# A change to a kernel

A Trainium2 kernel in raw Bass. Each change is traced through the code before it is run; then its result is given, and at the end why.

## The inputs

From the reference program:

~~~python
kernel_name = 'mk_gnn_resnorm_d1_gnn_r8_258065'
_drawn_inputs = setup_inputs
def setup_inputs(seed: int=0):
    np.random.seed(seed)
    _w = jnp.asarray
    def _rec_inputs():
        import jax
        import jax.numpy as jnp
        _gk = jax.random.key(seed)
        x = -0.0003713 + 1 * jax.random.normal(jax.random.fold_in(_gk, 1), (6250, 256), jnp.float32)
        src = jax.random.randint(jax.random.fold_in(_gk, 2), (100000,), 0, 6250, jnp.int32)
        dst = jax.random.randint(jax.random.fold_in(_gk, 3), (100000,), 0, 6250, jnp.int32)
        _o = jnp.argsort(dst, stable=True)
        src = src[_o]
        dst = dst[_o]
        edge_type_5 = jax.random.randint(jax.random.fold_in(_gk, 12), (100000,), 0, 5, jnp.int32)
        return (x, src, dst, edge_type_5)
    x, src, dst, edge_type_5 = _rec_inputs()
    def _L0_gnn_setup():
        import jax, jax.numpy as jnp
        import numpy as np
        N = 6250
        E = 100000
        IN = 256
        HEADS = 4
        OUT = 64
        R = 5
        HD = HEADS * OUT
        key = jax.random.key(seed)
        ks = jax.random.split(key, 10)
        x = jax.random.normal(ks[0], (N, IN), jnp.float32)
        src = jax.random.randint(ks[1], (E,), 0, N, jnp.int32)
        dst = jax.random.randint(ks[2], (E,), 0, N, jnp.int32)
        edge_index = jnp.stack([src, dst])
        edge_type = jax.random.randint(ks[3], (E,), 0, R, jnp.int32)
        wlim = float(np.sqrt(6.0 / (IN + HD)))
        blim = float(1.0 / np.sqrt(IN))
        Wq = jax.random.uniform(ks[4], (R, IN, HD), jnp.float32, -wlim, wlim)
        Wk = jax.random.uniform(ks[5], (R, IN, HD), jnp.float32, -wlim, wlim)
        Wv = jax.random.uniform(ks[6], (R, IN, HD), jnp.float32, -wlim, wlim)
        bq = jax.random.uniform(ks[7], (R, HD), jnp.float32, -blim, blim)
        bk = jax.random.uniform(ks[8], (R, HD), jnp.float32, -blim, blim)
        bv = jax.random.uniform(ks[9], (R, HD), jnp.float32, -blim, blim)
        bias = jnp.zeros((HD,), jnp.float32)
        return {'x': x, 'edge_index': edge_index, 'edge_type': edge_type, 'Wq': Wq, 'bq': bq, 'Wk': Wk, 'bk': bk, 'Wv': Wv, 'bv': bv, 'bias': bias}
    _L0_gnn_all = _L0_gnn_setup()
    _L0_gnn_in = {k: v for k, v in _L0_gnn_all.items() if k in ('Wq', 'bq', 'Wk', 'bk', 'Wv', 'bv', 'bias')}
    del _L0_gnn_all
    return {'x': x, 'src': src, 'dst': dst, 'edge_type_5': edge_type_5, 'L0_gnn_Wq': _L0_gnn_in['Wq'], 'L0_gnn_bq': _L0_gnn_in['bq'], 'L0_gnn_Wk': _L0_gnn_in['Wk'], 'L0_gnn_bk': _L0_gnn_in['bk'], 'L0_gnn_Wv': _L0_gnn_in['Wv'], 'L0_gnn_bv': _L0_gnn_in['bv'], 'L0_gnn_bias': _L0_gnn_in['bias']}
def setup_inputs(seed=0):
    import zlib
    import numpy as np
    out = dict(_drawn_inputs(seed))
    spreads = {'L0_gnn_bias': (0.0, 0.1)}
    factors = {'L0_gnn_bq': 3.653, 'L0_gnn_bk': 8.0}
    for name, (base, spread) in spreads.items():
        noise = np.random.default_rng([zlib.crc32(name.encode()), seed]).standard_normal(out[name].shape)
        drawn = base * np.exp(spread * noise) if base else spread * noise
        out[name] = jnp.asarray(drawn.astype(out[name].dtype))
    for name, factor in factors.items():
        out[name] = (out[name] * factor).astype(out[name].dtype)
    return out
~~~

## The kernel

This version passes the check below. Parts that the changes do not touch are left out, as marked.

~~~python
from contextlib import ExitStack
import concourse.bass as bass
from concourse import mybir
P = 128
def gnn_kernel(nc, x, src, dst, etype, Wq, bq, Wk, bk, Wv, bv, bias, out):
    f32, i32, u16, bf16 = mybir.dt.float32, mybir.dt.int32, mybir.dt.uint16, mybir.dt.bfloat16
    ALU, ACT, AX = mybir.AluOpType, mybir.ActivationFunctionType, mybir.AxisListType
    DVE, SPE, ACTE = mybir.EngineType.DVE, mybir.EngineType.SP, mybir.EngineType.Activation
    N, C = x.shape
    R = Wq.shape[0]
    H = 4
    D = C // H
    E = src.shape[0]
    KC = C // P
    NT = -(-N // P)
    LASTN = N - (NT - 1) * P
    SCALE = float(D) ** -0.5
    EPS = 1e-5
    BIG = 1.0e38
    UNITS = 3 * R
    QC = -(-R // 2)
    NOQ = NT * QC
    NO = NOQ + NT * R
    CH = 2 * C
    SRCS = 8192
    F = 1024
    FH = F // P
    T = 800
    FULL = E // T
    assert FULL * T == E and T + NT <= F and 96 < FULL <= P
    DUM = NT
    PAD = 1.9999998807907104
    HI = 8192
    DUMMY = R * SRCS
    G = 32
    NCK = -(-(E + P * NT) // (P * G))
    TT = NCK * G
    USED = -(-(E + P * NT) // P)
    SB = 4
    NSB = TT // SB
    PERC = G // SB
    AHEAD = 12
    LAG = AHEAD + 1
    ACT_TILES = SB - 1
    KL = 5
    KS = 22
    KSTEP = next(k for k in range(1, KS) if k * KL % KS == 1)
    QS = 3
    W = P + 3
    ACCW = P * NT
    N0MAX = P * NT
    assert TT - SB < USED <= TT
    RB = 32
    ROWS = -(-USED // FH)
    BLK = -(-(N * R + ROWS + ROWS * (RB - 1)) // (RB * P))
    NQ = BLK * RB
    EASE = 72
    assert F % RB == 0 and FH * P == F
    kv_tab = nc.dram_tensor("kv_tab", (R * N, 2 * C), f32).ap()
    q_tab = nc.dram_tensor("q_tab", (N * R, C), f32).ap()
    q_seg = nc.dram_tensor("q_seg", (NQ * P, C), f32).ap()
    seg_tab = nc.dram_tensor("seg_tab", (P * F // RB, RB), i32).ap()
    rel_tab = nc.dram_tensor("rel_tab", (P, F), bf16).ap()
    base_tab = nc.dram_tensor("base_tab", (P, FH), i32).ap()
# ... lines 65 to 68 left out
    NET = []
    TURNS = []
    cur = 1
    def add_layer(kind, dist):
        nonlocal cur
        NET.append((kind, dist, 0, cur))
        NET.append((kind, dist, 1, cur))
        cur = 1 - cur
# ... lines 77 to 96 left out
    OS = None
    for o in range(NO):
# ... lines 99 to 108 left out
        elif OS is None and pe_at >= sort_at + 100:
            OS = o
    OA = QC * (OS // QC + 1)
    OP = OS - 3
    assert OP not in turn_at and OP > max(turn_at)
    Z = NOQ - 3
    assert OS < OA < NOQ and Z + 15 + NCK + 4 < NO, Z
    ctx = ExitStack()
    with ctx:
        def sb(name, shape, dt=f32):
            return ctx.enter_context(nc.sbuf_tensor(name, shape, dt))
        def sem(name):
            return ctx.enter_context(nc.semaphore(name))
# ... lines 122 to 127 left out
        n0i = sb("n0i", [1, TT], i32)
# ... lines 129 to 131 left out
        XF = sb("XF", [P, NCK, P + 1], bf16)
        PEN = sb("PEN", [P, P + 1], bf16)
# ... lines 134 to 137 left out
        recT = sb("recT", [P, 2, 2, 32])
        acc = sb("acc", [P, 2, N0MAX + P + 1])
        REGION = 34394
        region = sb("region", [P, REGION])
        top = 0
        def cut(words):
            nonlocal top
            top += words
            assert top <= REGION, top
            return region[:, top - words:top]
# ... lines 148 to 150 left out
        XS = 4
        x_sb = cut(XS * C).rearrange("p (s c) -> p s c", s=XS)
        stage_q = cut(2 * R * C).rearrange("p (s w) -> p s w", s=2)
        PQ = 13
# ... lines 155 to 178 left out
        XT = bits_i.rearrange("p k n -> p (k n)").bitcast(f32)[:, 0:TT + 1]
# ... lines 180 to 182 left out
        rel_b, base_i = pqf[:, 2 * F:2 * F + F // 2].bitcast(bf16), pqf[:, 5 * F // 2:5 * F // 2 + FH].bitcast(i32)
        seg_r, first_r, cum = st0[:, 0:F].bitcast(i32), st0[:, F:2 * F], st1[:, 0:F]
        moved = first_r.bitcast(i32)
        tri, base_l = st0[:, 2 * F:2 * F + P], st0[:, 2 * F + P:2 * F + P + FH]
        nblk, b32 = st0[:, 2 * F + 2 * P:2 * F + 2 * P + 1], st0[:, 2 * F + 2 * P + 1:2 * F + 2 * P + 2]
        cmp32 = st0[:, 2 * F + 2 * P + 8:2 * F + 2 * P + 8 + RB]
        below = st0[:, 0:BLK * P].rearrange("p (b n) -> p b n", b=BLK)
        bval, bcnt, bmax = (pqf[:, 3 * F + 16 * u:3 * F + 16 * u + BLK] for u in range(3))
        top = 0
        RING = SB * KS * C
        ring_v = cut(RING + C)
        ring_k = ring_v[:, C:C + RING].rearrange("p (i l c) -> p i l c", i=SB, l=KS)
        ring_row = ring_v
        ring_v = ring_v[:, 0:RING].rearrange("p (i l c) -> p i l c", i=SB, l=KS)
        oneh = cut(2 * SB * W).rearrange("p (s i n) -> p s i n", s=2, i=SB)
        cols = cut(PERC * SB * 6).rearrange("p (s i h r) -> p s i h r", s=PERC, i=SB, h=2)
        sc = cut(2 * H * G).rearrange("p (s h g) -> p s h g", s=2, h=H)
        S_sb = cut(P)
        ends = cut(2 * P).rearrange("p (d n) -> p d n", d=2)
        M_sb, x_ex, D_sb = cut(P), cut(P), cut(P)
        full, d_sb, al = ends, x_ex, S_sb
        alT = cut(H * G).rearrange("p (h g) -> p h g", h=H)
        edge_rows = cut(4 * (P + 1))[0:1]
        rows = edge_rows.rearrange("p (d n) -> p d n", d=4)[:, :, 1:P + 1]
        cfw, cbw = edge_rows[:, 0:P + 1], edge_rows[:, P + 2:2 * P + 3]
        car = cut(2)
        XQ = 8
        late = top
        qring = cut(QS * SB * C).rearrange("p (s i w) -> p s i w", s=QS, i=SB)
        bcr = cut(QS * SB * P // 2).bitcast(bf16).rearrange("p (s w) -> p s w", s=QS)
        oht = cut(2 * SB * P).rearrange("p (s w) -> p s w", s=2)
# ... lines 214 to 230 left out
        sums = ctx.enter_context(nc.psum_tensor("sums", [P, 4, 512], f32))
        bank = [sums[:, i, :] for i in range(4)]
        pairs = ctx.enter_context(nc.psum_tensor("pairs", [P, 2, 512], f32))
        bank += [pairs[:, i, :] for i in range(2)]
        bank += [ctx.enter_context(nc.psum_tensor(f"bank{i}", [P, 512], f32)) for i in (6, 7)]
# ... lines 236 to 268 left out
        s_pay, s_agg, s_acc, s_recc = sem("s_pay"), sem("s_agg"), sem("s_acc"), sem("s_recc")
        s_pay_dve, s_placed, s_cols = sem("s_pay_dve"), sem("s_placed"), sem("s_cols")
# ... lines 271 to 278 left out
            def __init__(self, eng, sem):
                self.eng, self.sem, self.n = eng, sem, 0
            def go(self, ins):
                self.n += 1
                ins.then_inc(self.sem, 1)
            def join(self):
                self.eng.wait_ge(self.sem, self.n)
            def __call__(self, ins):
                self.go(ins)
                self.join()
        def chunk(o):
            if o < NOQ:
                c0 = (o % QC) * CH
                return o // QC, 2 * R * C + c0, min(CH, R * C - c0)
            return (o - NOQ) // R, (o - NOQ) % R * CH, CH
        def wait_evicted(eng, o):
            if o < OA:
                eng.wait_ge(s_evA, o + 1)
            else:
                eng.wait_ge(s_evD, o - OA + 1)
        def gathered(s):
            return 16 * SB * (s // KL + 1) - (16 * (TT - USED) if s == NSB - 1 else 0)
        def spot(s):
            return KSTEP * s % KS
        def piece(s):
            c, k = (s + 1) // PERC - 1, (s + 1) % PERC
            return (c, k) if 0 <= c < NCK else (0, PERC)
        def done_chunks(j):
            done = (j - EASE) * (NO - NOQ) // NQ
            return NOQ - OA + done if done > 0 else 0
        def wait_pq_out(eng):
            for i in range(PQ):
                eng.wait_ge(s_pqout[i], 16 * len(range(i, NQ, PQ)))
        def nodes(t):
            return P if t < NT - 1 else LASTN
        def group(g):
            assert NT % 4 == 1
            k = min(4, NT - 4 * g)
            return (P if 4 * g + k < NT else LASTN), 4 * (g % 2), k
        def parts(t):
            return ((0, P),) if t < NT - 1 else ((0, LASTN // 16 * 16), (LASTN // 16 * 16, LASTN))
        block = ctx.enter_context(nc.Block())
        @block.gpsimd
        def _(pool):
            c = Chain(pool, s_pool)
            def diagonal(t, base, step):
                c(nc.gpsimd.memset(t[:], 0.0))
                c(nc.gpsimd.affine_select(out=t[:], in_=t[:], compare_op=ALU.not_equal, fill=1.0,
                                          base=base, pattern=[[step, P]], channel_multiplier=1))
# ... lines 328 to 357 left out
            for b in range(BLK):
                pool.indirect_dma_start(seg_list[:, b * RB:(b + 1) * RB], None, seg_tab,
                                        bass.IndirectOffsetOnAxis(ap=blk_i[:, b:b + 1], axis=0)).then_inc(s_list, 16)
            pool.wait_ge(s_list, 16 * BLK)
            pool.wait_ge(s_qout[0], 16 * (NT // 2 + 2))
# ... lines 363 to 372 left out
            for s in range(NSB):
                if s >= KS - KL:
                    pool.wait_ge(s_agg, SB * (s - KS + KL + 1))
                if s >= KL:
                    pool.wait_ge(s_mul, 2 * (s - KL + 1))
# ... lines 378 to 392 left out
        def _(sp):
            def load_x(t):
                n = nodes(t)
                sp.dma_start(x_sb[0:n, t % XS, :], x[t * P:t * P + n, :]).then_inc(s_x[t % XS], 16)
# ... lines 397 to 413 left out
            def keep_queries(j):
                sp.wait_ge(s_pq[j % PQ], 16 * (j // PQ + 1))
                sp.dma_start(q_seg_rows[j // RB, j % RB], pq[:, j % PQ, :]).then_inc(s_pqout[j % PQ], 16)
# ... lines 417 to 429 left out
            for s in range(NSB):
# ... lines 431 to 438 left out
                for i in range(SB):
                    sp.dma_start(qring[:, s % QS, i, :], q_seg[bass.ds(at[i], P), :]).then_inc(s_gotq[s % QS], 16)
            sp.wait_ge(s_lift, 2 * NSB)
            sp.dma_start(bias_sb[:], bias.rearrange("(o c) -> o c", o=1).broadcast_to([P, C])).then_inc(s_bias, 16)
            def load_xf(t):
                for lo, hi in parts(t):
                    sp.dma_start(xf[lo:hi, t % XQ, :], x[t * P + lo:t * P + hi, :]).then_inc(s_xf[t % XQ], 16)
# ... lines 446 to 459 left out
        def _(pe):
            pe.wait_ge(s_const, 1)
            def turn_x(t):
                n = nodes(t)
                pe.wait_ge(s_x[t % XS], 16 * (t // XS + 1))
                if t > 0:
                    pe.wait_ge(s_xTc, t)
                for k in range(KC):
                    done = nc.tensor.transpose(bank[4][:, k * P:k * P + n], x_sb[0:n, t % XS, k * P:(k + 1) * P],
                                               ident[0:n, 0:n])
                done.then_inc(s_xT, 1)
            def turn_keys(m):
                entry, kind, b = TURNS[m]
                pe.wait_ge(s_sort, entry)
                if m >= 2 and kind == "toT":
                    pe.wait_ge(s_back, m // 2)
                for half in (1, 0) if kind == "toR" else (0, 1):
                    for f in range(4):
                        fh = 4 * half + f
                        done = nc.tensor.transpose(bank[5 + half][:, f * P:(f + 1) * P],
                                                   keys[b][:, fh * P:(fh + 1) * P], ident[:])
                    done.then_inc(s_turn, 1)
            def prefix():
                pe.wait_ge(s_nblk, 1)
                nc.tensor.matmul(bank[7][:, 0:1], tri[:], nblk[:], start=True, stop=True)
                nc.tensor.matmul(bank[7][:, P:2 * P], nblk[:].broadcast_to([P, P]), tri[:], start=True, stop=True
                                 ).then_inc(s_prefix, 1)
            def cast_rows():
                pe.wait_ge(s_node, 1)
                nc.tensor.matmul(bank[5][:, 0:512], sel0[:], nodef[:, 0:512], start=True, stop=True)
                nc.tensor.matmul(bank[6][:, 0:TT - 512], sel0[:], nodef[:, 512:TT], start=True, stop=True)
                for u, (who, whose, first) in enumerate(((sel0, segp[:, 1:], 0), (selL, segp[:, 1:], G - 1),
                                                         (sel0, nodef, 0), (selL, nodef, G - 1))):
                    done = nc.tensor.matmul(bank[7][:, u * NCK:(u + 1) * NCK], who[:], whose[:, first:TT:G],
                                            start=True, stop=True)
                done.then_inc(s_cast, 1)
            def shift_rows():
                pe.wait_ge(s_castc, 1)
                for b, lo, hi in ((5, 0, 512), (6, 512, TT)):
                    nc.tensor.matmul(bank[b][:, 0:hi - lo], shiftm[:], segp[:, lo + 1:hi + 1], start=True, stop=False)
                    done = nc.tensor.matmul(bank[b][:, 0:hi - lo], wrapm[:], segp[:, lo:hi], start=False, stop=True)
                done.then_inc(s_shift, 1)
            def turn_same(k):
                pe.wait_ge(s_rep, k + 1)
                if k >= 2:
                    pe.wait_ge(s_X, k - 1)
                b = bank[5 + k % 2]
                nc.tensor.transpose(b[:, 0:P], by_head[:, k % 2, :], ident[:])
                nc.tensor.transpose(b[:, P:P + 1], by_head_next[:, k % 2, :], ident[0:1, 0:1]).then_inc(s_XR, 1)
# ... lines 509 to 542 left out
            def turn_rows(c, m):
                pe.wait_ge(s_ends, 2 * c + m + 1)
                for u, col in enumerate((ends[:, 0, P - 1:P], ends[:, 1, 0:1],
                                         anyc[:, c, 2 - 2 * m:3 - 2 * m], anyc[:, c, 3 - 2 * m:4 - 2 * m])):
                    done = nc.tensor.transpose(bank[7][0:1, u * P:(u + 1) * P], col, ident[:])
                done.then_inc(s_rowT, 1)
            def turn_carries(c, m):
                pe.wait_ge(s_cr, 2 * c + m + 1)
                nc.tensor.transpose(bank[7][:, 0:1], cfw[:, 0:P], ident[0:1, 0:1])
                nc.tensor.transpose(bank[7][:, 1:2], cbw[:, 1:P + 1], ident[0:1, 0:1]).then_inc(s_carT, 1)
            def weights_a(s):
                c, k = piece(s)
                if k == 1:
                    turn_rows(c, 0)
                if k == 3:
                    turn_carries(c, 1)
                if k == 4:
                    pe.wait_ge(s_al, c + 1)
                    nc.tensor.transpose(bank[6][:, P:2 * P], al[:], ident[:]).then_inc(s_aT, 1)
            def weights_b(s):
                c, k = piece(s)
                if k == 0:
                    pe.wait_ge(s_sc, s + 1)
                    nc.tensor.transpose(bank[6][:, 0:P], sc[:, c % 2, :, :].rearrange("p h g -> p (h g)"), ident[:]
                                        ).then_inc(s_ST, 1)
                if k == 1:
                    turn_carries(c, 0)
                if k == 2:
                    turn_rows(c, 1)
            def aggregate(q):
                pe.wait_ge(s_oh, q + 1)
                if q > 0:
                    pe.wait_ge(s_cols, q)
                for i in range(SB):
                    if i < ACT_TILES:
                        pe.wait_ge(s_pay, ACT_TILES * q + i + 1)
                    else:
                        pe.wait_ge(s_pay_dve, q + 1)
                    for h in range(2):
                        done = nc.tensor.matmul(bank[i][:, h * W:(h + 1) * W], ring_v[:, i, spot(q), h * P:(h + 1) * P],
                                                oneh[:, q % 2, i, :], start=True, stop=True)
                    done.then_inc(s_agg, 1)
            def lift(s):
                pe.wait_ge(s_gotq[s % QS], 16 * SB * (s // QS + 1))
                pe.wait_ge(s_oht, s + 1)
                for half in range(2):
                    if s > 0:
                        pe.wait_ge(s_mul, 2 * (s - 1) + half + 1)
                    for i in (2 * half, 2 * half + 1):
                        done = nc.tensor.matmul(qk[:, i, :], oht[:, s % 2, i * P:(i + 1) * P], qring[:, s % QS, i, :],
                                                start=True, stop=True)
                    done.then_inc(s_lift, 1)
            pe.wait_ge(s_ready, 1)
            lift(0)
            for s in range(NSB + LAG):
# ... lines 598 to 603 left out
                weights_b(s)
            pe.wait_ge(s_placed, TT)
            pe.wait_ge(s_acc, TT)
            pe.wait_ge(s_recc, NCK)
            for u, t in enumerate((recM, recD, recS)):
                done = nc.tensor.transpose(bank[6][0:64, u * P:(u + 1) * P], t[:].rearrange("p s c -> p (s c)"), ident[:])
# ... lines 610 to 638 left out
        def _(act):
# ... lines 640 to 645 left out
            def copy_xT(t):
                n = nodes(t)
                act.wait_ge(s_xT, t + 1)
                nc.scalar.copy(acc[:, :, t * P:t * P + n],
                               bank[4][:, 0:C].rearrange("p (k n) -> p k n", k=KC)[:, :, 0:n]).then_inc(s_xTc, 1)
            def evict(o):
                t, c0, w = chunk(o)
                n = nodes(t)
                if o < NOQ and o % QC == 0 and t >= 2:
                    act.wait_ge(s_qout[t % 2], 16 * (t // 2))
                if o >= NOQ and (o - NOQ) % R == 0 and t >= 2:
                    act.wait_ge(s_kvout[t % 2], 16 * (t // 2))
                act.wait_ge(s_proj, o + 1)
                to = stage_q[0:n, t % 2, c0 - 2 * R * C:c0 - 2 * R * C + w] if o < NOQ else stage[0:n, t % 2, c0:c0 + w]
                nc.scalar.copy(to, bank[o % 4][0:n, 0:w]).then_inc(s_evA, 1)
            def store_kv(t):
                last = NOQ + R * (t + 1) - 1
                if last - R + 1 < OA:
                    wait_evicted(act, min(last, OA - 1))
                if last >= OA:
                    wait_evicted(act, last)
                for lo, hi in parts(t):
                    act.dma_start(kv_rows[t * P + lo:t * P + hi, :, :],
                                  stage[lo:hi, t % 2, :].rearrange("p (r c) -> p r c", r=R)).then_inc(s_kvout[t % 2], 16)
            def repeat_heads(k):
                act.wait_ge(s_XT, 1)
                if k >= 2:
                    act.wait_ge(s_XR, k - 1)
                nc.scalar.copy(by_head_next[:, k % 2, :].rearrange("p (h g) -> p h g", h=H),
                               XT[0:1, k * G + 1:(k + 1) * G + 1].unsqueeze(1).broadcast_to([1, H, G]))
                nc.scalar.copy(by_head[:, k % 2, :].rearrange("p (h g) -> p h g", h=H),
                               XT[:, k * G:(k + 1) * G].unsqueeze(1).broadcast_to([P, H, G])).then_inc(s_rep, 1)
            copy_xT(0)
            for o in range(NO):
# ... lines 680 to 683 left out
                if o in turn_at and TURNS[turn_at[o]][1] == "toR":
                    m = turn_at[o]
                    act.wait_ge(s_turn, 2 * m + 1)
                    nc.scalar.copy(keys[1 - TURNS[m][2]][:, 512:1024], bank[6][:]).then_inc(s_back, 1)
                if Z + 13 <= o < Z + 13 + NCK:
                    k = o - Z - 13
                    act.wait_ge(s_XR, k + 1)
                    nc.scalar.copy(XF[:, k, :], bank[5 + k % 2][:, 0:P + 1]).then_inc(s_X, 1)
                if Z + 12 <= o < Z + 12 + NCK:
                    repeat_heads(o - Z - 12)
# ... lines 694 to 700 left out
            def move_rows(n):
                act.wait_ge(s_rowT, n)
                nc.scalar.copy(rows[:], bank[7][0:1, :].rearrange("p (d n) -> p d n", d=4)).then_inc(s_row, 1)
            def move_carries(n):
                act.wait_ge(s_carT, n)
                nc.scalar.copy(car[:], bank[7][:, 0:2]).then_inc(s_car, 1)
            def weights_a(s):
                c, k = piece(s)
                if k == 1:
                    move_rows(2 * c + 1)
                if k == 2:
                    act.wait_ge(s_d, c + 1)
                    nc.scalar.activation(x_ex[:], d_sb[:], ACT.Exp, scale=SCALE).then_inc(s_exp, 1)
                    nc.scalar.copy(recM[:, :, c], M_sb[:, 0:P:P - 1])
                if k == 3:
                    move_carries(2 * c + 2)
            def take_weights(s):
                c, k = piece(s)
                if k == 4:
                    act.wait_ge(s_D, c + 1)
                    nc.scalar.copy(recD[:, :, c], D_sb[:, 0:P:P - 1])
                    act.wait_ge(s_aT, c + 1)
                    if c > 0:
                        act.wait_ge(s_pay, ACT_TILES * PERC * c)
                        act.wait_ge(s_pay_dve, PERC * c)
                    nc.scalar.copy(alT[:], bank[6][:, P:2 * P].rearrange("p (h g) -> p h g", h=H)).then_inc(s_alT, 1)
            def weights_b(s):
                c, k = piece(s)
                if k == 0:
                    act.wait_ge(s_ST, c + 1)
                    nc.scalar.copy(S_sb[:], bank[6][:, 0:P]).then_inc(s_S, 1)
                if k == 1:
                    move_carries(2 * c + 1)
                if k == 2:
                    move_rows(2 * c + 2)
            def payload(q, i):
                if i == 0:
                    act.wait_ge(s_alT, q // PERC + 1)
                    act.wait_ge(s_got[q % KL], gathered(q))
                g = SB * (q % PERC) + i
                for h in range(H):
                    done = nc.scalar.activation(ring_v[:, i, spot(q), h * D:(h + 1) * D],
                                                ring_v[:, i, spot(q), h * D:(h + 1) * D], ACT.Copy,
                                                scale=alT[:, h, g:g + 1])
                done.then_inc(s_pay, 1)
            def load_nodes(q):
                _, at = nc.values_load_multi_w_load_instructions(
                    n0i[0:1, q * SB:(q + 1) * SB], engines=[ACTE], min_val=0, max_val=N0MAX,
                    skip_runtime_bounds_check_because="the program limits them")
                return at
            def place_window(q, i, at):
                t = q * SB + i
                act.wait_ge(s_agg, t + 1)
                if t > 0:
                    act.wait_ge(s_placed, t)
                nc.scalar.copy(acc[:, :, bass.ds(at[i] + 1, P)],
                               bank[i][:, 0:2 * W].rearrange("p (h n) -> p h n", h=2)[:, :, 0:P]).then_inc(s_placed, 1)
            act.wait_ge(s_ready, 1)
            at = None
            for s in range(NSB + LAG + 1):
                u, q = s - AHEAD, s - LAG
                pays = 0 <= u < NSB
                if q > 0:
                    place_window(q - 1, 2, at)
                if pays:
                    payload(u, 0)
                if s > 0:
                    weights_b(s - 1)
                if q > 0:
                    place_window(q - 1, 3, at)
                if pays:
                    payload(u, 1)
                weights_a(s)
                if 0 <= q < NSB:
                    at = load_nodes(q)
                    place_window(q, 0, at)
                if pays:
                    payload(u, 2)
                if 0 <= q < NSB:
                    place_window(q, 1, at)
                take_weights(s)
            act.wait_ge(s_r4, 1)
            nc.scalar.activation(w4[0:64, :], d4[0:64, :], ACT.Exp, scale=SCALE).then_inc(s_r5, 1)
            def normalize(t):
                n = nodes(t)
                act.wait_ge(s_norm, t // 4 + 1)
                if t >= 8:
                    act.wait_ge(s_of[t % 8], 16 * (t // 8))
                nc.scalar.activation(of[0:n, t % 8, :], ys[0:n, t % 8, :], ACT.Identity,
                                     bias=shift[0:n, t % 8:t % 8 + 1], scale=rstd[0:n, t % 8:t % 8 + 1]
                                     ).then_inc(s_o, 1)
            for g in range((NT + 3) // 4):
                n, lo, k = group(g)
                act.wait_ge(s_var, 4 * g + k)
                nc.scalar.activation(std[0:n, lo:lo + k], mv[0:n, lo:lo + k, 1], ACT.Sqrt, bias=eps_t[0:n, :]
                                     ).then_inc(s_std, 1)
# ... lines 797 to 799 left out
        def _(dve):
# ... lines 801 to 809 left out
            c.go(nc.vector.memset(recD[:], 1.0))
            c.go(nc.vector.memset(recT[:], 0.0))
            dve.wait_ge(s_const, 1)
            c.go(nc.vector.tensor_scalar(first[:, T:T + DUM, 1], dum_i[:], float(HI), None, ALU.add))
            c(nc.vector.tensor_scalar(part_i[:, 1:2], part_i[:, 0:1], 1, None, ALU.bitwise_and))
            c.go(nc.vector.tensor_scalar(odd[:], part_i[:, 1:2], -2.0, 1.0, ALU.mult, ALU.add))
            c.go(nc.vector.tensor_tensor(signs[:], bits_i[:, 0:7, :], bits_i[:, 1:8, :], ALU.mult))
            c.go(nc.vector.tensor_copy(iota_f[:], iota_i[:]))
            c.go(nc.vector.tensor_copy(part_f[:], part_i[:, 0:1]))
            dve.wait_ge(s_edges, 96)
            c.go(nc.vector.scalar_tensor_tensor(out=first[:, 0:T, 0], in0=typ_i[:], scalar=float(SRCS), in1=src_i[:],
                                                op0=ALU.mult, op1=ALU.add))
            c(nc.vector.tensor_scalar(first[:, 0:T, 1], dst_i[:], float(HI), None, ALU.add))
            c(nc.vector.tensor_scalar(keys[1][:], keys[0][:], odd[:, 0:1], None, ALU.mult))
            def sort_entry(e):
# ... lines 825 to 827 left out
                if kind in ("flip", "half"):
# ... lines 829 to 838 left out
                    nc.vector.tensor_tensor(to[:, :, half, :], one, other_half,
                                            ALU.max if half else ALU.min).then_inc(s_sort, 1)
                else:
                    m = [u for u in range(len(TURNS)) if TURNS[u][0] == e - half and TURNS[u][1] != "toR"][0]
# ... lines 843 to 851 left out
            def indices(step):
# ... lines 853 to 870 left out
                if step == 4:
                    nc.vector.tensor_scalar(nodef[:], nodef[:], float(P * NT), None, ALU.min).then_inc(s_node, 1)
                    dve.wait_ge(s_node, 1)
                    c(nc.vector.tensor_scalar(n0i[:], nodef[0:1, :], float(N0MAX), None, ALU.min))
# ... lines 875 to 928 left out
            def ranks():
# ... lines 930 to 940 left out
                c(nc.vector.tensor_scalar(cmp32[:], iota_f[:, 0:RB], float(RB), cum[:, F - 1:F], ALU.mult, ALU.is_lt))
                nc.vector.tensor_reduce(nblk[:], cmp32[:], AX.X, ALU.add).then_inc(s_nblk, 1)
                nc.vector.scalar_tensor_tensor(out=rel_b.rearrange("p (f n) -> p f n", n=P),
                                               in0=cum.rearrange("p (f n) -> p f n", n=P), scalar=1.0,
# ... lines 945 to 982 left out
            for o in range(OS, NO):
                t, c0, w = chunk(o)
                n = nodes(t)
                if OA <= o < NOQ:
# ... lines 987 to 990 left out
                    nc.vector.tensor_tensor(stage_q[0:n, t % 2, q0:q0 + w], bank[o % 4][0:n, 0:w],
                                            bq_sb[0:n, q0:q0 + w], ALU.add).then_inc(s_evD, 1)
                if o >= NOQ:
                    if t >= 2 and c0 == 0:
                        dve.wait_ge(s_kvout[t % 2], 16 * (t // 2))
                    dve.wait_ge(s_proj, o + 1)
                    nc.vector.tensor_tensor(stage[0:n, t % 2, c0:c0 + w], bank[o % 4][0:n, 0:w],
                                            b_sb[0:n, c0:c0 + w], ALU.add).then_inc(s_evD, 1)
                if o >= Z + 4:
                    indices(o - Z)
# ... lines 1001 to 1010 left out
            def turned_one_hot(s):
                dve.wait_ge(s_rel[s % QS], 16 * (s // QS + 1))
                if s >= 2:
                    dve.wait_ge(s_lift, 2 * (s - 1))
                nc.vector.tensor_scalar(oht[:, s % 2, :], bcr[:, s % QS, :], part_f[:, 0:1], None, ALU.is_equal
                                        ).then_inc(s_oht, 1)
            def products(s, half):
                if half == 0:
                    dve.wait_ge(s_got[s % KL], gathered(s))
                dve.wait_ge(s_lift, 2 * s + half + 1)
                if s > 0:
                    dve.wait_ge(s_sc, s)
                two = slice(2 * half, 2 * half + 2)
                nc.vector.tensor_tensor(prod[:, two, :], ring_k[:, two, spot(s), :], qk[:, two, :], ALU.mult
                                        ).then_inc(s_mul, 1)
            def scores(s):
                dve.wait_ge(s_mul, 2 * s + 2)
                g = SB * (s % PERC)
                nc.vector.tensor_reduce(sc[:, (s // PERC) % 2, :, g:g + SB].rearrange("p h g -> p g h"),
                                        prod.rearrange("p i (h d) -> p i h d", h=H), AX.X, ALU.add).then_inc(s_sc, 1)
            def scans(to, data, flags, op, start):
                c.go(nc.vector.tensor_tensor_scan(to[:, 0, :], flags[:, 0:P], data[:], start[0], op[0], op[1]))
                return nc.vector.tensor_tensor_scan(to[:, 1, ::-1], flags[:, P:0:-1], data[:, ::-1], start[1],
                                                    op[0], op[1])
            def carries(k, m, op):
                dve.wait_ge(s_row, 2 * k + m + 1)
                c.go(nc.vector.tensor_tensor_scan(cfw[:, 1:P + 1], rows[:, 2, :], rows[:, 0, :], 0.0, op[0], op[1]))
                nc.vector.tensor_tensor_scan(cbw[:, P - 1::-1], rows[:, 3, ::-1], rows[:, 1, ::-1], 0.0, op[0], op[1]
                                             ).then_inc(s_cr, 1)
            peak, total = (ALU.add, ALU.max), (ALU.mult, ALU.add)
            def weights_a(s):
                k, age = piece(s)
                if age == 1:
                    c(nc.vector.tensor_scalar(PEN[:], XF[:, k, :], 1.0, BIG, ALU.subtract, ALU.mult))
                    dve.wait_ge(s_S, k + 1)
                    scans(ends, S_sb, PEN, peak, (-BIG, -BIG)).then_inc(s_ends, 1)
                if age == 2:
                    dve.wait_ge(s_car, 2 * k + 1)
                    c(scans(full, S_sb, PEN, peak, (car[:, 0:1], car[:, 1:2])))
                    c(nc.vector.tensor_tensor(M_sb[:], full[:, 0, :], full[:, 1, :], ALU.max))
                    nc.vector.tensor_tensor(d_sb[:], S_sb[:], M_sb[:], ALU.subtract).then_inc(s_d, 1)
                if age == 3:
                    carries(k, 1, total)
            def weights_b(s):
                k, age = piece(s)
                if age == 1:
                    carries(k, 0, peak)
                if age == 2:
                    dve.wait_ge(s_exp, k + 1)
                    scans(ends, x_ex, XF[:, k, :], total, (0.0, 0.0)).then_inc(s_ends, 1)
                if age == 3:
                    dve.wait_ge(s_car, 2 * k + 2)
                    c(scans(full, x_ex, XF[:, k, :], total, (car[:, 0:1], car[:, 1:2])))
                    c(nc.vector.tensor_tensor(D_sb[:], full[:, 0, :], full[:, 1, :], ALU.add))
                    nc.vector.tensor_tensor(D_sb[:], D_sb[:], x_ex[:], ALU.subtract).then_inc(s_D, 1)
                    dve.wait_ge(s_D, k + 1)
                    c(nc.vector.reciprocal(al[:], D_sb[:]))
                    nc.vector.tensor_tensor(al[:], al[:], x_ex[:], ALU.mult).then_inc(s_al, 1)
            def one_hot(q):
                for i in range(SB):
                    t = q * SB + i
                    done = nc.vector.tensor_scalar(oneh[:, q % 2, i, :], iota_f[:, 1:W + 1], nrel[:, t:t + 1], None, ALU.is_equal)
                done.then_inc(s_oh, 1)
            def payload(q):
                dve.wait_ge(s_alT, q // PERC + 1)
                i = SB - 1
                g = SB * (q % PERC) + i
                v = ring_v[:, i, spot(q), :].rearrange("p (h d) -> p h d", h=H)
                nc.vector.tensor_tensor(v, v, alT[:, :, g:g + 1].broadcast_to([P, H, D]), ALU.mult).then_inc(s_pay_dve, 1)
            def take_columns(q):
                dve.wait_ge(s_placed, SB * (q + 1))
                nc.vector.tensor_copy(cols[:, q % PERC],
                                      sums[:, :, 0:2 * W].rearrange("p i (h n) -> p i h n", h=2)[:, :, :, P:W]
                                      ).then_inc(s_cols, 1)
                dve.wait_ge(s_cols, q + 1)
                if q % PERC == PERC - 1:
                    nc.vector.tensor_reduce(recT[:, :, :, q // PERC],
                                            cols.rearrange("p s i h r -> p h r (s i)")[:, :, 0:2, :], AX.X, ALU.add
                                            ).then_inc(s_recc, 1)
            def load_nodes(q):
                n = min(2, NSB - q)
                _, at = nc.values_load_multi_w_load_instructions(
                    n0i[0:1, q * SB:(q + n) * SB], engines=[DVE], min_val=0, max_val=N0MAX,
                    skip_runtime_bounds_check_because="the program limits them")
                return at
            def add_first(q, i, at):
                t, col = q * SB + i, at[(q % 2) * SB + i]
                if t > 0:
                    dve.wait_ge(s_acc, t)
                nc.vector.tensor_tensor(acc[:, :, bass.ds(col, 1)], acc[:, :, bass.ds(col, 1)],
                                        cols[:, q % PERC, i, :, 2:3], ALU.add).then_inc(s_acc, 1)
            c(nc.vector.memset(acc[:, :, 0:1], 0.0))
            turned_one_hot(0)
            turned_one_hot(1)
            at = None
            for s in range(NSB + LAG + 2):
                u, q = s - AHEAD, s - LAG
                adds = 0 <= q - 2 < NSB
                if adds and q % 2 == 0:
                    at = load_nodes(q - 2)
                if s < NSB:
                    products(s, 0)
                if adds:
                    add_first(q - 2, 0, at)
                if s < NSB:
                    products(s, 1)
                if adds:
                    add_first(q - 2, 1, at)
                if 0 <= u < NSB:
                    payload(u)
                if 0 <= q - 1 < NSB:
                    take_columns(q - 1)
                weights_a(s)
                if adds:
                    add_first(q - 2, 2, at)
                if s < NSB:
                    scores(s)
                if s + 2 < NSB:
                    turned_one_hot(s + 2)
                if adds:
                    add_first(q - 2, 3, at)
                if 0 <= q + 1 < NSB:
                    one_hot(q + 1)
                weights_b(s)
            dve.wait_ge(s_agg, TT)
            dve.wait_ge(s_r1, 1)
            turned = bank[6]
            for to, u in ((M4, 0), (D4, 1)):
                pick = turned[0:64, u * P:(u + 1) * P].rearrange("r (h g) -> r h g", h=H)
                c.go(nc.vector.tensor_copy(to[0:32, :], pick[0:32, :, 0]))
                c.go(nc.vector.tensor_copy(to[32:64, :], pick[32:64, :, G - 1]))
            c.join()
            nc.vector.tensor_copy(segc[0:64, :], turned[0:64, 2 * P:2 * P + 1]).then_inc(s_r2, 1)
            dve.wait_ge(s_r2, 1)
            c(nc.vector.tensor_scalar(eq[0:64, :], recS[0:64].rearrange("p s c -> p (s c)"), segc[0:64, 0:1], None,
                                      ALU.is_equal))
            c(nc.vector.tensor_scalar(pn[0:64, :], eq[0:64, :], 1.0, BIG, ALU.subtract, ALU.mult))
            dve.wait_ge(s_r3, 1)
            c(nc.vector.tensor_tensor(mk[0:64], bank[7][0:64, 0:256].rearrange("p (h n) -> p h n", h=H),
                                      pn[0:64, :].unsqueeze(1).broadcast_to([64, H, 64]), ALU.add))
            c(nc.vector.tensor_reduce(mg4[0:64, :], mk[0:64], AX.X, ALU.max))
            nc.vector.tensor_tensor(d4[0:64, :], M4[0:64, :], mg4[0:64, :], ALU.subtract).then_inc(s_r4, 1)
            dve.wait_ge(s_r5, 1)
# ... lines 1154 to 1167 left out
            c.go(nc.vector.tensor_tensor(pairV[:, :, 1, 0:NCK - 1], heads, pairV[:, :, 0, 0:NCK - 1], ALU.subtract))
            c(nc.vector.tensor_tensor(pairV[:, :, 0, 0:NCK - 1], tails, pairV[:, :, 0, 0:NCK - 1], ALU.add))
            def add_record(j, at, width, values):
                if j > 0:
                    dve.wait_ge(s_racc, j)
                nc.vector.tensor_tensor(acc[:, :, bass.ds(at, width)], acc[:, :, bass.ds(at, width)], values, ALU.add
                                        ).then_inc(s_racc, 1)
            for lo in range(NCK, 2 * NCK, 4):
# ... lines 1176 to 1189 left out
            def moments(t):
                n = nodes(t)
                dve.wait_ge(s_yp, t + 1)
                dve.wait_ge(s_xb, t + 1)
                if t >= 8:
                    dve.wait_ge(s_o, t - 7)
                nc.vector.tensor_tensor(ys[0:n, t % 8, :], bank[t % 4][0:n, 0:C], xf[0:n, t % XQ, :], ALU.add
                                        ).then_inc(s_y, 1)
                dve.wait_ge(s_y, t + 1)
                c(nc.vector.bn_stats(stats[0:n, t % 2, :], ys[0:n, t % 8, :]))
                nc.vector.bn_aggr(mv[0:n, t % 8, :], stats[0:n, t % 2, :]).then_inc(s_var, 1)
            def scale(g):
                n, lo, k = group(g)
                dve.wait_ge(s_var, 4 * g + k)
                dve.wait_ge(s_std, g + 1)
                c(nc.vector.reciprocal(rstd[0:n, lo:lo + k], std[0:n, lo:lo + k]))
                nc.vector.scalar_tensor_tensor(out=shift[0:n, lo:lo + k], in0=mv[0:n, lo:lo + k, 0], scalar=-1.0,
                                               in1=rstd[0:n, lo:lo + k], op0=ALU.mult, op1=ALU.mult).then_inc(s_norm, 1)
# ... lines 1208 to 1212 left out
_INS = ["x", "src", "dst", "edge_type_5", "L0_gnn_Wq", "L0_gnn_bq", "L0_gnn_Wk", "L0_gnn_bk", "L0_gnn_Wv",
        "L0_gnn_bv", "L0_gnn_bias"]
def kernel(**inputs):
    import numpy as np
    import concourse.bacc as bacc
    from concourse.bass_utils import run_bass_kernel_spmd as run
    nc = bacc.Bacc("TRN2", target_bir_lowering=False, num_devices=1)
    arrays = {f"in_{n}": np.ascontiguousarray(inputs[n]) for n in _INS}
    args = [nc.dram_tensor(n, a.shape, mybir.dt.from_np(a.dtype), kind="ExternalInput").ap()
            for n, a in arrays.items()]
    out = nc.dram_tensor("out_0", inputs["x"].shape, mybir.dt.float32, kind="ExternalOutput").ap()
    gnn_kernel(nc, *args, out)
    return run(nc, [arrays], core_ids=[0]).results[0]["out_0"]
~~~

## The check

Each version is built for the chip and then run in the instruction-level simulator with its race detector on. The run must end, and the outputs must be finite and agree with the reference within bounds. A version can fail by a data race, a semaphore race, a deadlock, NaN or inf, wrong values, a read of memory that it has not written, or a refusal by the build. The simulator fills memory that was never written with NaN and refuses most reads of bytes that still belong to an earlier tile.

## Change 1, to the kernel above

~~~diff
--- before.py
+++ after.py
@@ -195,7 +195,8 @@
         ring_row = ring_v
         ring_v = ring_v[:, 0:RING].rearrange("p (i l c) -> p i l c", i=SB, l=KS)
         oneh = cut(2 * SB * W).rearrange("p (s i n) -> p s i n", s=2, i=SB)
-        cols = cut(PERC * SB * 6).rearrange("p (s i h r) -> p s i h r", s=PERC, i=SB, h=2)
+        CS = 2 * PERC
+        cols = cut(CS * SB * 6).rearrange("p (s i h r) -> p s i h r", s=CS, i=SB, h=2)
         sc = cut(2 * H * G).rearrange("p (s h g) -> p s h g", s=2, h=H)
         S_sb = cut(P)
         ends = cut(2 * P).rearrange("p (d n) -> p d n", d=2)
@@ -733,19 +734,21 @@
                     move_carries(2 * c + 1)
                 if k == 2:
                     move_rows(2 * c + 2)
-            def payload(q, i):
-                if i == 0:
+            def payload(q, i, pair):
+                if i == 0 and pair == 0:
                     act.wait_ge(s_alT, q // PERC + 1)
                     act.wait_ge(s_got[q % KL], gathered(q))
                 g = SB * (q % PERC) + i
-                for h in range(H):
+                for h in (2 * pair, 2 * pair + 1):
                     done = nc.scalar.activation(ring_v[:, i, spot(q), h * D:(h + 1) * D],
                                                 ring_v[:, i, spot(q), h * D:(h + 1) * D], ACT.Copy,
                                                 scale=alT[:, h, g:g + 1])
-                done.then_inc(s_pay, 1)
+                if pair == 1:
+                    done.then_inc(s_pay, 1)
             def load_nodes(q):
+                n = min(2, NSB - q)
                 _, at = nc.values_load_multi_w_load_instructions(
-                    n0i[0:1, q * SB:(q + 1) * SB], engines=[ACTE], min_val=0, max_val=N0MAX,
+                    n0i[0:1, q * SB:(q + n) * SB], engines=[ACTE], min_val=0, max_val=N0MAX,
                     skip_runtime_bounds_check_because="the program limits them")
                 return at
             def place_window(q, i, at):
@@ -753,32 +756,35 @@
                 act.wait_ge(s_agg, t + 1)
                 if t > 0:
                     act.wait_ge(s_placed, t)
-                nc.scalar.copy(acc[:, :, bass.ds(at[i] + 1, P)],
+                nc.scalar.copy(acc[:, :, bass.ds(at[(q % 2) * SB + i] + 1, P)],
                                bank[i][:, 0:2 * W].rearrange("p (h n) -> p h n", h=2)[:, :, 0:P]).then_inc(s_placed, 1)
+            def take_columns(q):
+                if q % PERC == 0 and q >= CS:
+                    act.wait_ge(s_acc, SB * (q - PERC))
+                    act.wait_ge(s_recc, q // PERC - 1)
+                nc.scalar.copy(cols[:, q % CS], sums[:, :, 0:2 * W].rearrange("p i (h n) -> p i h n", h=2)[:, :, :, P:W]
+                               ).then_inc(s_cols, 1)
             act.wait_ge(s_ready, 1)
             at = None
             for s in range(NSB + LAG + 1):
                 u, q = s - AHEAD, s - LAG
-                pays = 0 <= u < NSB
-                if q > 0:
-                    place_window(q - 1, 2, at)
+                pays, places = 0 <= u < NSB, q > 0
+                for i in range(SB):
+                    if places:
+                        place_window(q - 1, i, at)
+                    if pays and i < 3:
+                        payload(u, i // 2, i % 2)
+                    if i == 0 and s > 0:
+                        weights_b(s - 1)
+                if places:
+                    take_columns(q - 1)
+                weights_a(s)
                 if pays:
-                    payload(u, 0)
-                if s > 0:
-                    weights_b(s - 1)
-                if q > 0:
-                    place_window(q - 1, 3, at)
-                if pays:
-                    payload(u, 1)
-                weights_a(s)
-                if 0 <= q < NSB:
+                    for i, pair in ((1, 1), (2, 0), (2, 1)):
+                        payload(u, i, pair)
+                take_weights(s)
+                if 0 <= q < NSB and q % 2 == 0:
                     at = load_nodes(q)
-                    place_window(q, 0, at)
-                if pays:
-                    payload(u, 2)
-                if 0 <= q < NSB:
-                    place_window(q, 1, at)
-                take_weights(s)
             act.wait_ge(s_r4, 1)
             nc.scalar.activation(w4[0:64, :], d4[0:64, :], ACT.Exp, scale=SCALE).then_inc(s_r5, 1)
             def normalize(t):
@@ -1077,16 +1083,9 @@
                 g = SB * (q % PERC) + i
                 v = ring_v[:, i, spot(q), :].rearrange("p (h d) -> p h d", h=H)
                 nc.vector.tensor_tensor(v, v, alT[:, :, g:g + 1].broadcast_to([P, H, D]), ALU.mult).then_inc(s_pay_dve, 1)
-            def take_columns(q):
-                dve.wait_ge(s_placed, SB * (q + 1))
-                nc.vector.tensor_copy(cols[:, q % PERC],
-                                      sums[:, :, 0:2 * W].rearrange("p i (h n) -> p i h n", h=2)[:, :, :, P:W]
-                                      ).then_inc(s_cols, 1)
-                dve.wait_ge(s_cols, q + 1)
-                if q % PERC == PERC - 1:
-                    nc.vector.tensor_reduce(recT[:, :, :, q // PERC],
-                                            cols.rearrange("p s i h r -> p h r (s i)")[:, :, 0:2, :], AX.X, ALU.add
-                                            ).then_inc(s_recc, 1)
+            def sum_records(k):
+                nc.vector.tensor_reduce(recT[:, :, :, k], cols[:, k % 2 * PERC:(k % 2 + 1) * PERC].rearrange(
+                    "p s i h r -> p h r (s i)")[:, :, 0:2, :], AX.X, ALU.add).then_inc(s_recc, 1)
             def load_nodes(q):
                 n = min(2, NSB - q)
                 _, at = nc.values_load_multi_w_load_instructions(
@@ -1098,7 +1097,7 @@
                 if t > 0:
                     dve.wait_ge(s_acc, t)
                 nc.vector.tensor_tensor(acc[:, :, bass.ds(col, 1)], acc[:, :, bass.ds(col, 1)],
-                                        cols[:, q % PERC, i, :, 2:3], ALU.add).then_inc(s_acc, 1)
+                                        cols[:, q % CS, i, :, 2:3], ALU.add).then_inc(s_acc, 1)
             c(nc.vector.memset(acc[:, :, 0:1], 0.0))
             turned_one_hot(0)
             turned_one_hot(1)
@@ -1111,26 +1110,27 @@
                 if s < NSB:
                     products(s, 0)
                 if adds:
+                    dve.wait_ge(s_cols, q - 1)
                     add_first(q - 2, 0, at)
                 if s < NSB:
                     products(s, 1)
                 if adds:
                     add_first(q - 2, 1, at)
-                if 0 <= u < NSB:
-                    payload(u)
-                if 0 <= q - 1 < NSB:
-                    take_columns(q - 1)
                 weights_a(s)
                 if adds:
                     add_first(q - 2, 2, at)
                 if s < NSB:
                     scores(s)
+                if 0 <= u < NSB:
+                    payload(u)
                 if s + 2 < NSB:
                     turned_one_hot(s + 2)
                 if adds:
                     add_first(q - 2, 3, at)
                 if 0 <= q + 1 < NSB:
                     one_hot(q + 1)
+                if adds and (q - 2) % PERC == PERC - 1:
+                    sum_records((q - 2) // PERC)
                 weights_b(s)
             dve.wait_ge(s_agg, TT)
             dve.wait_ge(s_r1, 1)
~~~

### Trace

1. The hunks in order.
 - `cols`: PERC=8 slots become CS=16, which adds 192 words per partition.
 - ACT `payload`: gains `pair`, two heads per call. `s_pay` rises on pair 1.
 - ACT `load_nodes`: takes two blocks, so eight values. `place_window` indexes `at[(q % 2) * SB + i]`.
 - ACT `take_columns`: new. It reads `sums` (banks 0-3), writes `cols[:, q % CS]`, raises `s_cols`, and waits on `s_acc` and `s_recc` each eighth block.
 - ACT loop: places all four windows of q-1, takes the columns, and loads nodes at the end of even q.
 - DVE `take_columns`: removed along with its wait on `s_placed`. `sum_records` keeps the reduction.
 - DVE loop: `wait_ge(s_cols, q - 1)` before `add_first`, `payload` later, `sum_records` after `one_hot`.

2. Constants: NT=49, NCK=26, TT=832, NSB=208, LAG=13, AHEAD=12. The growth is 768 B per partition. The region also holds cuts on lines left out, so its total cannot be formed.

3. Payload calls at one ACT trip. The loop gives (0,0) at i=0, (0,1) at i=1 and (1,0) at i=2, then (1,1), (2,0), (2,1). Each of three tiles gets heads 0-1 and then 2-3, and one increment, so `s_pay` still reaches 3q+i+1. The arrival wait at `i == 0 and pair == 0` precedes all of them. Pair 0 carries no increment, but it precedes pair 1 on ScalarE, whose queue the Trainium skill calls strict FIFO. The counts agree.

4. Node values. At q=0 the end of the trip loads blocks 0 and 1. Trip q=1 places block 0 with values 0-3. Trip q=2 places block 1 with values 4-7 and only then loads blocks 2 and 3. The last trip, s=221, has q=208 and places block 207 with values 4-7, from the load at q=206. Indices hold.

5. PSUM reads against PE. `take_columns(q-1)` follows `place_window(q-1, 3)`, which waited for `s_agg` at 4q. PE `aggregate(q)` waits for `s_cols` at q before any matmul into banks 0-3. The last window copy is ahead of the column copy on the same FIFO engine. Both are legal ScalarE reads of PSUM, written to SBUF. No bank conflict is visible here.

6. Could the sixteen slots of `cols` be overwritten early? At q=16, ACT waits for `s_acc` ≥ 32 and `s_recc` ≥ 1. Slots 0-7 belong to blocks 0-7, whose 32 adds and one reduction are then finished. At q=24 the values are 64 and 2, covering blocks 8-15. Slots inside a half are covered by the wait at its first block. `sum_records(k)` runs after DVE has waited for `s_cols` ≥ 8k+8, so all eight slots are written. Reuse is ordered.

7. `acc`. `add_first(q-2)` follows `s_cols` ≥ q-1, so the windows through q-2 have been placed. Later windows write from n0+1 upward, and the add touches column n0, provided n0 does not fall as tiles go on. The producing code for n0 is partly left out, so that premise is not checked. The largest window ends at N0MAX+128, inside a width of N0MAX+129.

8. Could the moved waits form a cycle? The printed calls suggest that PE trip s runs `aggregate(s-13)`, though the lines that call it are left out. It needs `take_columns(q-1)`, which ACT issues in trip s before `weights_a(s)`. ACT's earlier waits there concern block q-1 and `weights_b(s-1)`. At `take_columns(16)` ACT needs reduction 0, which DVE reaches after block 7. No cycle is visible in the printed lines.

9. The removed DVE block had `dve.wait_ge(s_placed, SB * (q + 1))`, called with q-1, so DVE waited in trip s for `s_placed` ≥ 4q. Each placed window followed `s_agg`, so that wait also proved `aggregate(q-1)` finished. What else used that proof? The same trip calls `one_hot(q+1)`, writing `oneh[:, (q+1) % 2, i, :]`. That slot is the one that `aggregate(q-1)` reads as `oneh[:, q % 2, i, :]`, since q+1 and q-1 have one parity.

10. The new wait in that trip is `dve.wait_ge(s_cols, q - 1)`. It proves `take_columns(q-2)`, hence `aggregate(q-2)`, one block short. `one_hot` itself contains no wait. `add_first` waits only on `s_acc`, DVE's own semaphore.

11. Might `products` close it through `s_lift`? Lift(s) could be issued after `aggregate(q-1)` on PE, but the order inside the PE trip is on lines left out. The tail decides without them. For s ≥ 208 there is no `products`, `scores` or `turned_one_hot`.

12. Tail trip s=213: q=200, u=201. `piece(213)` gives k=6, so DVE `weights_a` and `weights_b` do nothing. The DVE waits are:
 - `s_cols` ≥ 199,
 - `s_acc`,
 - and in `payload(201)` `s_alT` ≥ 26.

 The `s_alT` value comes from ACT's trip 211, and it proves nothing about `aggregate(199)`. In that ACT trip, q is 198 and windows of block 197 are placed.

13. DVE then runs `one_hot(201)` into slot 1. `aggregate(199)` reads slot 1 and itself waits for `s_cols` ≥ 199, the very value that releases DVE. So both start from one event: PE runs eight fp32 matmuls, while DVE does small adds, one payload and then the slot's overwrite. Nothing orders the last matmul reads before that write. The `sum_records` step follows `one_hot` and has no wait either. The situation repeats up to q=206.

14. The other direction stays ordered: `aggregate(q)` waits for `s_oh` ≥ q+1. Only the reuse of the two `oneh` slots lost its guard.

15. Weighing: the payload split, node loads, the `cols` ring and the PSUM reads close on printed lines. The space total and hidden producers remain open but show no fault. The tail of DVE writes `oneh` with no happens-before from the PE reads two blocks earlier, whatever the hidden PE order. A race detector should report this write-after-read conflict, possibly before any wrong value is compared. The forecast is a data race on `oneh`.

Verdict before the run: it fails with a data race (chance of passing: 5 in 100).

### Result

The version failed with a data race.

~~~text
RaceCondition: Single-core race (core 0)
WRITE(region) without proper synchronization with prior op READ(region) which is PE instruction #1280, but this WRITE is only synchronized with PE instructions through #1278.
Prior Instruction I-13908 :  PE Matmult out=[dt.float32@sums_set+131:[[2048, 128], [1, 131]]] in=[dt.float32@region_set+22784:[[34394, 128], [1, 131]], dt.float32@region_set+128:[[34394, 128], [1, 128]]] start_tensor_calc=True stop_tensor_calc=True tile_size=(128, 128) tile_position=(0, 0)  update:S[s_agg]++1
Current Instruction I-34373 : DVE TensorScalarPtr out=[dt.float32@region_set+22784:[[34394, 128], [1, 131]]] in=[dt.float32@iota_f_set+1:[[132, 128], [1, 131]], dt.float32@nrel_set+8:[[832, 128], [1, 1]]] op0=AluOpType.is_equal reverse0=False op1=AluOpType.bypass reverse1=False apply_transpose=False is_tensor_scalar_addr=False is_scalar_tensor_tensor=False is_tensor_tensor_scan=False negate_second_output=False 
~~~

## Trying a fix

Steps 9 and 10 found it. `nrel_set+8` is tile 8, `one_hot(2)`, at `region_set+22784`; PE #1280 is `aggregate(0)`'s second matmul on tile 0. This hits at q=1, before `adds` holds. `one_hot(q)` itself needs `s_agg` ≥ SB * (q - 1), covering head and tail.

~~~diff
--- before.py
+++ after.py
@@ -1074,4 +1074,6 @@
                     nc.vector.tensor_tensor(al[:], al[:], x_ex[:], ALU.mult).then_inc(s_al, 1)
             def one_hot(q):
+                if q >= 2:
+                    dve.wait_ge(s_agg, SB * (q - 1))
                 for i in range(SB):
                     t = q * SB + i
~~~

Before `one_hot(2)` DVE now waits for `s_agg` ≥ 4, which the last matmul of `aggregate(0)` raises; `one_hot(207)` waits for 824, so every slot reuse is covered. `aggregate(q-2)` needs no one-hot later than q-2, and its payloads and columns come earlier, so a cycle is unlikely. No space is added. A second fault hidden behind this one, around `cols`, `acc` or left-out PE lines, is the main remaining risk. Chance of passing: 87 in 100.

The patched version passed the check.

The run confirms that the race on `oneh` is gone and that no other fault shows in the simulator; the patched version was not run on a chip. The patch cures the fault. The wait asks only for the block that last read the slot and takes back no part of the change. Nothing in the printed lines calls for another mend.

## Why change 1 failed

Before the change, the wait on `s_placed` in DVE's `take_columns` protected the slot: every placed window had waited on `s_agg`, so the matmuls that read the slot were finished. The rule, from the Trainium skill's big-picture page, is that engines order only through semaphores and unsynced access to the same memory is a real hazard. A chip could read overwritten one-hots, depending on timing (not run).

The trace in hindsight. The forecast was right. Step 9 decided it: the removed `s_placed` wait also guarded the reuse of the two `oneh` slots. Steps 12 and 13 argued the race only in the tail, at `one_hot(201)`; the checker met it at the first reuse. Step 11 left open whether `s_lift` closes the earlier trips; the message shows that it does not at s=14. Step 8 listed ACT's earlier waits incompletely: `payload(u, 0, 0)` also waits there for `s_alT` and `s_got`. Steps 8 and 11 rested on left-out PE lines, and step 7 on the order of n0; the patched version leaves those parts of the change in place, and no fault shows there in the simulator.

To carry over. When a block moves to another engine, list every buffer that its waits protected on the old engine, and check every reuse of each ring slot: a new wait may cover too few blocks, and at the first reuse a wait under a loop condition may not yet run.
